# A change to a kernel

A Trainium2 kernel in raw Bass. Each change is traced through the code before it is run; then its result is given, and at the end why.

## The inputs

From the reference program:

~~~python
kernel_name = 'mk_macaron_d2_jaxref_r4_6c9dce'
~~~

The reference program's inputs, by name, type and shape:

~~~text
L0_attn_x: float32 [2, 2048, 256]
L0_attn_W_in: float32 [256, 512]
L0_attn_conv_w: float32 [256, 1, 3]
L0_attn_W_B: float32 [256, 16]
L0_attn_W_C: float32 [256, 16]
L0_attn_W_delta: float32 [256, 256]
L0_attn_delta_base: float32 [256]
L0_attn_W_tau: float32 [256, 256]
L0_attn_A_log: float32 [256, 16]
L0_attn_W_out: float32 [256, 256]
L0_ffn_w_gate: float32 [704, 256]
L0_ffn_w_up: float32 [704, 256]
L0_ffn_w_down: float32 [256, 704]
L1_attn_W_qkv: float32 [256, 3072]
L1_attn_W_o1: float32 [1024, 256]
L1_attn_W_o2: float32 [256, 256]
L1_attn_gamma: float32 [256]
L1_ffn_Wg: float32 [256, 16]
L1_ffn_bg: float32 [16]
L1_ffn_W1: float32 [16, 256, 1024]
L1_ffn_b1: float32 [16, 1024]
L1_ffn_W2: float32 [16, 1024, 256]
L1_ffn_b2: float32 [16, 256]
~~~

## The kernel

This version passes the check below. Parts that the changes do not touch are left out, as marked.

~~~python
from contextlib import ExitStack
import numpy as np
import concourse.bass as bass
from concourse import mybir
F32 = mybir.dt.float32
BF16 = mybir.dt.bfloat16
F16 = mybir.dt.float16
I32 = mybir.dt.int32
U32 = mybir.dt.uint32
ALU = mybir.AluOpType
ACT = mybir.ActivationFunctionType
AX = mybir.AxisListType
P = 128
D = 256
KD = D // P
BATCH, SEQ = 2, 2048
TOK = BATCH * SEQ
NT = TOK // P
GRP = 512
NG = TOK // GRP
GT = GRP // P
LN_EPS = 1e-5
FFN = 704
FT = -(-FFN // P)
# ... lines 25 to 27 left out
        self.eng, self.sem, self.base, self.n = eng, sem, 0, 0
# ... lines 29 to 47 left out
PRIMED = 1
def prime(eng, *sems):
    for sem in sems:
        eng.sem_inc(sem, PRIMED)
# ... lines 52 to 65 left out
        block = ctx.enter_context(nc.Block())
        @block.gpsimd
        def _(pool):
            pool.memset(ident[:, :], 0.0).then_inc(zeroed, 1)
            pool.wait_ge(zeroed, 1)
            pool.affine_select(out=ident[:, :], in_=ident[:, :], compare_op=ALU.not_equal, fill=1.0,
                               base=0, pattern=[[-1, P]], channel_multiplier=1).then_inc(filled, 1)
            pool.wait_ge(filled, 1)
NORM_STEPS_DVE = 8
def norm_stats(nc, ctx, name):
    sb = lambda n, s: ctx.enter_context(nc.sbuf_tensor(f"{name}_{n}", s, F32))
    sem = lambda n: nc.alloc_semaphore(name=f"{name}_{n}")
# ... lines 78 to 82 left out
def norm_vector(nc, dve, X, n, tiles=(0, NT)):
# ... lines 84 to 115 left out
    c.link(dve.tensor_reduce(amax, blocks(src), AX.X, ALU.max, apply_absolute_value=True))
# ... lines 117 to 124 left out
def fp4_scaled(eng, y, scale, dst, nb, parts=P):
# ... lines 126 to 131 left out
def ffn_weights(nc, ident, wg_dram, wu_dram, wd_dram, parked):
    sizes = [min(P, FFN - r * P) for r in range(FT)]
    with ExitStack() as ctx:
        sb = lambda n, s: ctx.enter_context(nc.sbuf_tensor(n, s, F32))
        sem = lambda n: nc.alloc_semaphore(name=n)
# ... lines 137 to 144 left out
        loaded, quant, turn, copied, chain, stored, cleared = map(
            sem, ("w_loaded", "w_quantised", "w_turned_s", "w_copied", "w_chain", "w_stored", "w_cleared"))
        block = ctx.enter_context(nc.Block())
# ... lines 148 to 156 left out
        def _(sp):
            for w, dram in enumerate((wg_dram, wu_dram)):
                full = (FT - 1) * P
                sp.dma_start(w_in[:, w * FT * D:(w * FT + FT - 1) * D].rearrange("p (r d) -> p r d", d=D),
                             dram[0:full, :].rearrange("(r p) d -> p r d", p=P)).then_inc(loaded, 16)
                sp.dma_start(w_in[0:sizes[-1], (w * FT + FT - 1) * D:(w + 1) * FT * D],
                             dram[full:FFN, :]).then_inc(loaded, 16)
            sp.dma_start(wd_in[:, :].rearrange("p (r f) -> p r f", f=FFN),
                         wd_dram.rearrange("(r p) f -> p r f", p=P)).then_inc(loaded, 16)
            sp.wait_ge(copied, len(jobs))
            sp.dma_start(parked[:, 0:KD * 2 * FFN], wguT[:, :]).then_inc(stored, 16)
            sp.dma_start(parked[:, KD * 2 * FFN:], wdT[:, :]).then_inc(stored, 16)
            sp.wait_ge(stored, 32)
        @block.vector
        def _(dve):
            c = Chain(dve, chain)
            dve.memset(wdT[:, (FT - 1) * D:FT * D], 0.0).then_inc(cleared, 1)
            dve.wait_ge(loaded, 5 * 16)
            for n, (src, first, width, size, _) in enumerate(lots):
                if n >= 2:
                    dve.wait_ge(turn, turned_by(n - 2))
                dst = wq[0:size, (n % 2) * FULL:(n % 2) * FULL + width]
                fp4(dve, c, src[0:size, first:first + width], dst, y, step, amax, scale, inv, width // QB, size)\
                    .then_inc(quant, 1)
                dve.wait_ge(quant, n + 1)
        @block.tensor
        def _(pe):
            for j, (n, kind, r, size, width, at) in enumerate(jobs):
                pe.wait_ge(quant, n + 1)
                if j >= 2:
                    pe.wait_ge(copied, j - 1)
                for c in range(-(-width // P)):
                    cols = min(P, width - c * P)
                    first = (n % 2) * FULL + at + c * P
                    last = pe.transpose(turned[j % 2][0:cols, c * P:c * P + size], wq[0:size, first:first + cols],
                                        ident[0:size, 0:size])
                last.then_inc(turn, 1)
        @block.scalar
        def _(act):
            act.wait_ge(cleared, 1)
            for j, (n, kind, r, size, width, at) in enumerate(jobs):
                act.wait_ge(turn, j + 1)
                for c in range(-(-width // P)):
                    cols = min(P, width - c * P)
                    if kind == "gu":
                        w, rt = divmod(r, FT)
                        dst = wguT[0:cols, c * 2 * FFN + w * FFN + rt * P:c * 2 * FFN + w * FFN + rt * P + size]
                    else:
                        dst = wdT[0:cols, c * D + r * P:c * D + (r + 1) * P]
                    last = act.copy(dst, turned[j % 2][0:cols, c * P:c * P + size])
                last.then_inc(copied, 1)
            act.wait_ge(copied, len(jobs))
# ... lines 209 to 216 left out
def ffn(nc, X, ident, parked, name):
# ... lines 218 to 220 left out
    with ExitStack() as ctx:
        sb = lambda n, s: ctx.enter_context(nc.sbuf_tensor(f"{name}_{n}", s, F32))
        ps = lambda n: ctx.enter_context(nc.psum_tensor(f"{name}_{n}", [P, 512], F32))
        sem = lambda n: nc.alloc_semaphore(name=f"{name}_{n}")
        norm = norm_stats(nc, ctx, name)
        wguT, wdT = sb("wguT", [P, KD * 2 * FFN]), sb("wdT", [P, FT * D])
        w_loaded = sem("w_loaded")
# ... lines 228 to 235 left out
        xn_ready, rounded, xq_ready, hq_ready, x_turned, xT_ready, gate_ready, up_ready, silu_ready, h_taken, \
            h_turned, hT_ready, out_ready, added, chain = map(sem, (
                "xn_ready", "rounded", "xq_ready", "hq_ready", "x_turned", "xT_ready", "gate_ready", "up_ready",
                "silu_ready", "h_taken", "h_turned", "hT_ready", "out_ready", "added", "chain"))
        block = ctx.enter_context(nc.Block())
# ... lines 241 to 243 left out
        def _(sp):
            sp.dma_start(wguT[:, :], parked[:, 0:KD * 2 * FFN]).then_inc(w_loaded, 16)
            sp.dma_start(wdT[:, :], parked[:, KD * 2 * FFN:]).then_inc(w_loaded, 16)
# ... lines 247 to 287 left out
        def _(pool):
            def slot(t, b, has_x, has_h):
                pool.wait_ge(rounded, t + 3)
                if has_x:
                    wait_unless_first(pool, x_turned, t + 1)
                    fp4_scaled(pool, inputs(y, b), scale[:, b * NB + NH:(b + 1) * NB], inputs(q, b), NB - NH)\
                        .then_inc(xq_ready, 1)
                if has_h:
                    wait_unless_first(pool, h_turned, t - 1)
                    fp4_scaled(pool, hidden(y, b), scale[:, b * NB:b * NB + NH], hidden(q, b), NH)\
                        .then_inc(hq_ready, 1)
            ffn_slots(pool, slot)
# ... lines 300 to 360 left out
def load_x(nc, X, x_dram):
    with ExitStack() as ctx:
        x_loaded = nc.alloc_semaphore(name="x_loaded")
        block = ctx.enter_context(nc.Block())
        @block.sync
        def _(sp):
            sp.dma_start(X[:, :].rearrange("p (t d) -> p t d", d=D),
                         x_dram.rearrange("b (t p) d -> p (b t) d", p=P)).then_inc(x_loaded, 16)
            sp.wait_ge(x_loaded, 16)
# ... lines 370 to 372 left out
        block = ctx.enter_context(nc.Block())
        @block.sync
        def _(sp):
            sp.dma_start(out.rearrange("b (t p) d -> p (b t) d", p=P),
                         X[:, :].rearrange("p (t d) -> p t d", d=D)).then_inc(x_stored, 16)
            sp.wait_ge(x_stored, 16)
S_N = 16
CHUNKS = SEQ // GRP
EPS_BAR = 1e-6
def mamba(nc, X, ident, dram, name="mix"):
    with ExitStack() as outer:
        keep = lambda n, s, dt=F32: outer.enter_context(nc.sbuf_tensor(f"{name}_{n}", s, dt))
# ... lines 385 to 389 left out
        A = keep("A", [P, KD * S_N])
# ... lines 391 to 395 left out
def mamba_project(nc, X, ident, dram, val, gate, mean, rstd, name):
    with ExitStack() as ctx:
        sb = lambda n, s: ctx.enter_context(nc.sbuf_tensor(f"{name}_{n}", s, F32))
        ps = lambda n: ctx.enter_context(nc.psum_tensor(f"{name}_{n}", [P, 512], F32))
        sem = lambda n: nc.alloc_semaphore(name=f"{name}_{n}")
# ... lines 401 to 406 left out
        w_loaded, xn_ready, x_turned, xT_ready, z_ready, z_taken, kept = map(
            sem, ("w_loaded", "xn_ready", "x_turned", "xT_ready", "z_ready", "z_taken", "stats_kept"))
        block = ctx.enter_context(nc.Block())
        @block.sync
        def _(sp):
            sp.dma_start(w_in[:, :].rearrange("p (c n) -> p c n", c=KD),
                         dram["W_in"].rearrange("(c p) n -> p c n", p=P)).then_inc(w_loaded, 16)
# ... lines 414 to 473 left out
def mamba_delta(nc, dram, val, u, BC, A, w_out, name):
    with ExitStack() as ctx:
        sb = lambda n, s: ctx.enter_context(nc.sbuf_tensor(f"{name}_{n}", s, F32))
        ps = lambda n: ctx.enter_context(nc.psum_tensor(f"{name}_{n}", [P, 512], F32))
        sem = lambda n: nc.alloc_semaphore(name=f"{name}_{n}")
# ... lines 479 to 495 left out
        block = ctx.enter_context(nc.Block())
        @block.sync
        def _(sp):
            parts = lambda ap: ap.rearrange("(c p) n -> p c n", p=P)
            halves = lambda t: t[:, :].rearrange("p (c n) -> p c n", c=KD)
            for dst, src in ((halves(conv_w), dram["conv_w"].rearrange("(c p) o k -> p c (o k)", p=P)),
                             (halves(w_delta), parts(dram["W_delta"])), (halves(w_tau), parts(dram["W_tau"])),
                             (halves(w_out), parts(dram["W_out"])), (halves(a_log), parts(dram["A_log"])),
                             (base[:, :], dram["delta_base"].rearrange("(c p) -> p c", p=P)),
                             (halves(w_bc)[:, :, 0:S_N], parts(dram["W_B"])),
                             (halves(w_bc)[:, :, S_N:2 * S_N], parts(dram["W_C"]))):
                sp.dma_start(dst, src, allow_slow_non_contiguous=True).then_inc(w_loaded, 16)
# ... lines 508 to 619 left out
def mamba_scan(nc, X, ident, delta, gate, du, BC, A, w_out, mean, rstd, name):
    W = KD * GRP
    AHEAD = 2
    with ExitStack() as ctx:
        sb = lambda n, s: ctx.enter_context(nc.sbuf_tensor(f"{name}_{n}", s, F32))
        ps = lambda n: ctx.enter_context(nc.psum_tensor(f"{name}_{n}", [P, 512], F32))
        sem = lambda n: nc.alloc_semaphore(name=f"{name}_{n}")
# ... lines 627 to 637 left out
        set_up, b_ready, c_ready, bars_ready, pair_ready, factors, input_ready, scanned, hc_ready, summed, \
            yg_ready, out_ready, added, chain, xn_chain, pool_chain, expm1_ready, inverse_ready, b_copied = map(sem, (
# ... lines 640 to 642 left out
        block = ctx.enter_context(nc.Block())
# ... lines 644 to 650 left out
        def _(pool):
            prime(pool, *[input_ready] * AHEAD)
            c = Chain(pool, pool_chain)
            def body(g, last):
                for n in range(S_N):
                    b, unit = n % 2, g * S_N + n
# ... lines 657 to 675 left out
        def _(act):
            act.wait_ge(set_up, 1)
            def body(g, last):
                x = [delta[:, bass.ds(g * GRP + m * TOK, GRP)] for m in range(KD)]
                for n in range(S_N):
                    b, unit = n % 2, g * S_N + n
# ... lines 682 to 688 left out
                    for m in range(KD):
                        done = act.activation(cols(a_bar, b, m), x[m], ACT.Exp, scale=a(m, A))
# ... lines 691 to 695 left out
        def _(dve):
# ... lines 697 to 704 left out
            def make_input(g, n):
                b, unit = n % 2, g * S_N + n
# ... lines 707 to 718 left out
            def recur(g, n):
                b, unit = n % 2, g * S_N + n
# ... lines 721 to 730 left out
                for m in range(KD):
                    at = m * S_N + n
                    dve.tensor_copy(state[:, at:at + 1], hs[:, (m + 1) * GRP - 1:(m + 1) * GRP])
                    done = dve.tensor_tensor(cols(hc, b, m), cols(hs, 0, m), c_ps[b][:, :], ALU.mult)
# ... lines 735 to 747 left out
            def body(g, last, out_of_before):
# ... lines 749 to 760 left out
                for m in range(KD):
                    done = dve.tensor_tensor(cols(yg, 0, m), y_ps[m][:, :],
# ... lines 763 to 772 left out
        def _(pe):
# ... lines 774 to 780 left out
            def body(g, last):
                pe.wait_ge(yg_ready, PRIMED + g)
                for n in range(S_N):
                    unit = g * S_N + n
# ... lines 785 to 789 left out
                    for m in range(KD):
                        done = pe.matmul(y_ps[m][:, :], ident[:, :], cols(hc, n % 2, m),
# ... lines 792 to 798 left out
                for j in range(GT):
                    for c in range(KD):
                        done = pe.matmul(out_ps[j // 2][:, (j % 2) * D:(j % 2 + 1) * D],
# ... lines 802 to 813 left out
def moe(nc, X, ident, dram, name):
    slots_in = nc.dram_tensor(f"{name}_slots_in", (TOK, D), F32, kind="Internal").ap()
    slots_out = nc.dram_tensor(f"{name}_slots_out", (TOK, D), F32, kind="Internal").ap()
    with ExitStack() as outer:
        keep = lambda n, s, dt=F32: outer.enter_context(nc.sbuf_tensor(f"{name}_{n}", s, dt))
# ... lines 819 to 824 left out
        w_loaded = [ksem("w_loaded0"), ksem("w_loaded1")]
# ... lines 826 to 837 left out
def moe_route(nc, X, ident, dram, wide, weight, put, get, slots_in, load_expert, name):
    NE = NT * EXPERTS
    with ExitStack() as ctx:
        sb = lambda n, s, dt=F32: ctx.enter_context(nc.sbuf_tensor(f"{name}_{n}", s, dt))
        ps = lambda n: ctx.enter_context(nc.psum_tensor(f"{name}_{n}", [P, 512], F32))
        sem = lambda n: nc.alloc_semaphore(name=f"{name}_{n}")
# ... lines 844 to 852 left out
        before, ones = sb("before", [P, P], BF16), sb("ones", [P, P], BF16)
# ... lines 854 to 865 left out
        block = ctx.enter_context(nc.Block())
        @block.sync
        def _(sp):
            sp.dma_start(wg[:, :].rearrange("p (c e) -> p c e", c=KD),
                         dram["Wg"].rearrange("(c p) e -> p c e", p=P)).then_inc(w_loaded, 16)
            sp.dma_start(bg[:, :], dram["bg"].rearrange("(a e) -> a e", a=1).to_broadcast([P, EXPERTS]))\
                .then_inc(w_loaded, 16)
            load_expert(sp, 0, 0)
            load_expert(sp, 1, 1)
            sp.wait_ge(zero_set, 1)
            sp.dma_start(slots_in.rearrange("(t p) d -> p t d", p=P),
                         zero[:, :].unsqueeze(1).to_broadcast([P, NT, D])).then_inc(zeroed, 16)
            sp.wait_ge(zeroed, 16)
# ... lines 879 to 984 left out
def moe_experts(nc, ident, w1, w2, b1, b2, w_loaded, load_expert, slots_in, slots_out, name):
    with ExitStack() as ctx:
        sb = lambda n, s: ctx.enter_context(nc.sbuf_tensor(f"{name}_{n}", s, F32))
        ps = lambda n: ctx.enter_context(nc.psum_tensor(f"{name}_{n}", [P, 512], F32))
        sem = lambda n: nc.alloc_semaphore(name=f"{name}_{n}")
# ... lines 990 to 995 left out
        x_loaded = [sem("x_loaded0"), sem("x_loaded1")]
        stored = [sem("stored0"), sem("stored1")]
        x_turned, xT_ready, h_ready, relu_ready, y_ready, y_taken = map(sem, (
            "x_turned", "xT_ready", "h_ready", "relu_ready", "y_ready", "y_taken"))
        block = ctx.enter_context(nc.Block())
# ... lines 1001 to 1005 left out
        def _(sp):
            load_x(sp, 0, 0)
            load_x(sp, 1, 1)
            with sp.Fori(0, EXPERTS // 2 - 1) as k:
                for b in range(2):
                    e = k * 2 + b
                    sp.wait_ge(x_turned, e + 1)
                    load_x(sp, e + 2, b)
                    sp.wait_ge(y_taken, PRIMED + e + 1)
                    load_expert(sp, e + 2, b)
        @block.gpsimd
        def _(pool):
            with pool.Fori(0, EXPERTS // 2) as k:
                for b in range(2):
                    e = k * 2 + b
                    pool.wait_ge(y_taken, PRIMED + e + 1)
                    pool.dma_start(slots_out[bass.ds(e * CAP, CAP), :].rearrange("(s p) d -> p s d", p=P),
                                   y[:, b * CT * D:(b + 1) * CT * D].rearrange("p (s d) -> p s d", d=D))\
                        .then_inc(stored[b], 16)
            for half in stored:
                pool.wait_ge(half, EXPERTS // 2 * 16)
        @block.tensor
        def _(pe):
            prime(pe, h_ready, y_ready)
            def turn(e, b, loads):
                pe.wait_ge(x_loaded[b], loads * 16)
                pe.wait_ge(xT_ready, PRIMED + e)
                for s in range(CT):
                    for c in range(KD):
                        at = (b * CT + s) * D + c * P
                        last = pe.transpose(xT_ps[:, c * CAP + s * P:c * CAP + (s + 1) * P],
                                            x[:, at:at + P], ident[:, :])
                last.then_inc(x_turned, 1)
# ... lines 1039 to 1107 left out
def moe_combine(nc, X, wide, weight, get, slots_out, name):
    PARTS = 4
    with ExitStack() as ctx:
        fetched = [nc.alloc_semaphore(name=f"{name}_fetched{i}") for i in range(PARTS)]
        added = nc.alloc_semaphore(name=f"{name}_added")
        block = ctx.enter_context(nc.Block())
        @block.gpsimd
        def _(pool):
            for t in range(NT):
                pool.indirect_dma_start(wide[:, t * D:(t + 1) * D], None, slots_out,
                                        bass.IndirectOffsetOnAxis(ap=get[:, t:t + 1], axis=0))\
                    .then_inc(fetched[t * PARTS // NT], 16)
        @block.vector
        def _(dve):
            for i in range(PARTS):
                dve.wait_ge(fetched[i], NT // PARTS * 16)
                with dve.Fori(i * NT // PARTS, (i + 1) * NT // PARTS) as t:
                    dve.scalar_tensor_tensor(out=X[:, rows(t)], in0=wide[:, rows(t)], scalar=weight[:, bass.ds(t, 1)],
                                             in1=X[:, rows(t)], op0=ALU.mult, op1=ALU.add).then_inc(added, 1)
            dve.wait_ge(added, NT)
HEADS, HEAD = 16, 64
PAIR = 2 * HEAD
PAIRS = HEADS // 2
INNER = HEADS * HEAD
QT = SEQ // P
SPAN = 1024
# ... lines 1134 to 1136 left out
def rope_tables():
    f = np.float32
    inv_freq = (f(1.0) / f(10000.0) ** (np.arange(0, HEAD, 2, dtype=f) / f(HEAD))).astype(f)
    freqs = np.arange(SEQ, dtype=f)[:, None] * inv_freq[None, :]
# ... lines 1141 to 1143 left out
    return np.ascontiguousarray(np.stack([np.tile(cos, (2, 1)), np.tile(sin, (2, 1))]).astype(f))
def attention(nc, X, ident, dram, rope, name="att"):
    with ExitStack() as outer:
# ... lines 1147 to 1161 stand in the diff
        ps = lambda n: ctx.enter_context(nc.psum_tensor(f"{name}_{n}", [P, 512], F32))
        sem = lambda n: nc.alloc_semaphore(name=f"{name}_{n}")
        w = sb("w", [P, KD * 3 * INNER])
        peak, peaks = sb("peak", [P, KD * 3]), sb("peaks", [P, 3])
        top, diagonal, ones = sb("top", [P, 1]), sb("diagonal", [P, 3]), sb("ones", [P, P])
        turn_ps, spread_ps = ps("turn"), ps("spread")
# ... lines 1168 to 1170 left out
        block = ctx.enter_context(nc.Block())
        @block.sync
        def _(sp):
            for c in range(KD):
                sp.dma_start(w[:, c * 3 * INNER:(c + 1) * 3 * INNER], dram["W_qkv"][c * P:(c + 1) * P, :])\
                    .then_inc(loaded[c], 16)
        @block.vector
        def _(dve):
# ... lines 1179 to 1194 left out
            k.link(dve.tensor_copy(unit[:, :], spread_ps[:, 0:3]))
            k.link(dve.reciprocal(per_unit[:, :], unit[:, :]))
            k.link(dve.tensor_tensor(soft[:, :], unit[:, 0:1], unit[:, 1:2], ALU.mult))
            k.link(dve.tensor_scalar(soft[:, :], soft[:, :], HEAD ** -0.5, None, ALU.mult))
        @block.tensor
        def _(pe):
            pe.wait_ge(peaks_ready, 1)
# ... lines 1202 to 1208 stand in the diff
        ps = lambda n: ctx.enter_context(nc.psum_tensor(f"{name}_{n}", [P, 512], F32))
        sem = lambda n: nc.alloc_semaphore(name=f"{name}_{n}")
# ... lines 1211 to 1218 stand in the diff
            for t in range(QT + 1):
                b = t % 2
                if t < QT:
                    if t >= 2:
                        dve.wait_ge(x_turned, t - 1)
                    dve.tensor_scalar(xn[:, b * D:(b + 1) * D], X[:, (T0 + t) * D:(T0 + t + 1) * D],
                                      norm["mean"][:, T0 + t:T0 + t + 1], norm["rstd"][:, T0 + t:T0 + t + 1],
                                      ALU.subtract, ALU.mult).then_inc(xn_ready, 1)
                if t >= 1:
                    m = t - 1
                    dve.wait_ge(xh_ready, m + 1)
# ... lines 1230 to 1233 left out
                    last.then_inc(xl_ready, 1)
            dve.wait_ge(xl_ready, QT)
        @block.tensor
        def _(pe):
            for t in range(QT):
                b = t % 2
                pe.wait_ge(xn_ready, t + 1)
                if t >= 2:
                    pe.wait_ge(xl_ready, t - 1)
                for c in range(KD):
                    last = pe.transpose(xT_ps[b][:, c * P:(c + 1) * P], xn[:, b * D + c * P:b * D + (c + 1) * P],
                                        ident[:, :])
                last.then_inc(x_turned, 1)
        @block.scalar
        def _(act):
            norm_scalar(nc, act, norm, (T0, T0 + QT))
            for t in range(QT):
                act.wait_ge(x_turned, t + 1)
                for c in range(KD):
                    last = act.copy(xh[:, c * SEQ + t * P:c * SEQ + (t + 1) * P], xT_ps[t % 2][:, c * P:(c + 1) * P])
                last.then_inc(xh_ready, 1)
CH = SEQ // GRP
# ... lines 1256 to 1267 left out
def pieces_of_head():
    pieces = []
    for Q in range(CH):
        pieces += [(Q, [(k, 0, 0), (k + 1, GRP, 0)]) for k in range(0, Q * GT, 2)]
        pieces += [(Q, [(Q * GT, 0, 0), (Q * GT + 1, GRP, 1)]), (Q, [(Q * GT + 2, 0, 2), (Q * GT + 3, 2 * P, 3)])]
    return pieces
SLOTS, PIECES_S = slots_of_head(), pieces_of_head()
# ... lines 1275 to 1287 stand in the diff
    return kind in {-1: (MIDDLE, LATE, LAST, AFTER), 0: (FIRST, MIDDLE, LATE, LAST), 1: (BEFORE, FIRST, MIDDLE, LATE)}[rel]
def has_piece(kind, m):
    return has_pair(kind, 0 if m >= 0 else -1)
# ... lines 1291 to 1293 left out
def side_job(kind, v):
    if v not in SIDE or not has_pair(kind, SIDE[v][2]):
        return None
# ... lines 1297 to 1313 stand in the diff
        sem = lambda n: nc.alloc_semaphore(name=f"{name}_{n}")
        W3 = 3 * KD * PAIR
        cos, sin = sb("cos", [P, SEQ]), sb("sin", [P, SEQ])
        w_pair, wh, wl = sb("w_pair", [P, W3]), sb("wh", [P, W3], F16), sb("wl", [P, W3], F16)
        wo = sb("wo", [P, 2 * D])
# ... lines 1319 to 1330 left out
        prob_high, prob_low = sb("prob_high", [P, 2 * SPAN], F16), sb("prob_low", [P, 2 * SPAN], F16)
        neg_max, max_row = sb("neg_max", [P, 2 * (QT + SB)]), sb("max_row", [QT, 2 * P], F16)
        inv = sb("inv", [P, GT])
        heads, headsT = sb("heads", [P, QT * PAIR]), sb("headsT", [P, 2 * GRP])
        score = [ps("score0", SPAN), ps("score1", SPAN)]
        peek_ps, o_ps, side_ps = ps("peek", SPAN), ps("o"), ps("side")
# ... lines 1337 to 1346 stand in the diff
        block = ctx.enter_context(nc.Block())
        MASKS, Q_STACKS, K_STACKS, CROSSINGS = 6, 4, 6, 4
        qk_count = lambda p, i: p * QK_JOBS + i
        v_count = lambda p, i: p * V_JOBS + i
        turn_count = lambda p, i: p * TURN_JOBS + i
        out_count = lambda p, i: p * OUT_JOBS + i + PRIMED
# ... lines 1353 to 1363 left out
        def rotate(eng, c, t, i, kind):
# ... lines 1365 to 1368 left out
            eng.wait_ge(crossed_over[r], crossed_count(p, i))
            eng.tensor_tensor(raw[:, ring], raw[:, ring], cos[:, at], ALU.mult).then_inc(rope_step, 1)
            c.n += 1
            c.link(eng.tensor_tensor(crossed[:, ring], crossed[:, ring], sin[:, at], ALU.mult))
            c.link(eng.tensor_tensor(raw[:, ring], raw[:, ring], crossed[:, ring], ALU.add), (tables, 32))
            if kind != BEFORE or i >= 2:
                wait_apart(eng, stacked[r], stacked_count(p, i), (tables, 32))
            c.link(eng.tensor_scalar(high(r), raw[:, ring], 1.0, None, ALU.mult))
            eng.tensor_tensor(low16(r), raw[:, ring], high(r), ALU.subtract).then_inc(roped, 1)
# ... lines 1378 to 1390 stand in the diff
                    for i in range(QK_JOBS):
                        if i + 1 < QK_JOBS:
# ... lines 1393 to 1412 stand in the diff
                if not isinstance(p, int):
                    used, there = sp.to_reg(used), sp.to_reg(there)
                wait_unless_first(sp, scored, used)
                sp.wait_ge(stacked[0], there)
                sp.dma_start(q_shift[h][0:HEAD, :], q_both[h][0:HEAD, b * SEQ:(b + 1) * SEQ]).then_inc(shifted[h], 16)
            def cross(t, i):
                ring = slice(i % 2 * GRP, (i % 2 + 1) * GRP)
                sp.wait_ge(raw_ready, qk_count(t + 1, i + 1))
# ... lines 1421 to 1423 left out
            def stack(t, b, i, kind):
# ... lines 1425 to 1430 left out
                sp.wait_ge(roped, ready)
# ... lines 1432 to 1444 left out
        def _(pool):
            pool.memset(mask16[:, :], 0.0).then_inc(masks, 1)
            pool.memset(maskT16[:, :], 0.0).then_inc(masks, 1)
            pool.tensor_copy(ident16[:, :], ident[:, :]).then_inc(masks, 1)
            pool.memset(v_cols[:, :, ONE:ONE + 1], 1.0).then_inc(masks, 1)
            pool.wait_ge(masks, 4)
            pool.affine_select(out=mask16[:, :], in_=mask16[:, :], compare_op=ALU.is_ge, fill=MASKED, base=0,
                               pattern=[[-1, P]], channel_multiplier=1).then_inc(masks, 1)
            pool.affine_select(out=maskT16[:, :], in_=maskT16[:, :], compare_op=ALU.is_ge, fill=MASKED, base=0,
                               pattern=[[1, P]], channel_multiplier=-1).then_inc(masks, 1)
# ... lines 1455 to 1461 stand in the diff
                    for i in range(QK_JOBS):
                        rotate(pool, cr, t, i, kind)
                if kind in (BEFORE, FIRST, MIDDLE):
                    split_weights(t + 2)
            def split_weights(p):
                cw.start(p * W_STEPS)
                if not (isinstance(p, int) and p == 0):
                    pool.wait_ge(v_projected, v_count(p, 0))
                wait_apart(pool, w_loaded, (p + 1) * 3 * 16, (masks, MASKS))
                for w in range(3):
                    mine = w_pair[:, w * KD * PAIR:(w + 1) * KD * PAIR]
                    ins = pool.tensor_scalar(mine, mine, per_unit[:, w:w + 1], None, ALU.mult)
                    if w < 2:
                        ins.then_inc(w_step, 1)
                        cw.n += 1
                cw.link(ins, (masks, MASKS))
                cw.link(pool.tensor_scalar(wh[:, :], w_pair[:, :], 1.0, None, ALU.mult))
                pool.tensor_tensor(wl[:, :], w_pair[:, :], wh[:, :], ALU.subtract).then_inc(w_split, 1)
                assert cw.n == W_STEPS
            in_turns(pool, turn)
        @block.tensor
        def _(pe):
# ... lines 1484 to 1490 stand in the diff
                    if v >= 2 and has_piece(kind, v - 2) or v < 2 and has_piece(kind, -1):
                        weigh(t, b, v - 2)
                    peek_at = slot_at(kind, v)
                    if peek_at:
                        peek(t, b, *peek_at)
                    job = side_job(kind, v)
                    if job:
                        side(t, b, *job)
            def side(t, b, job, before):
                if before:
                    what, i, rel = before
                    p = t + rel
                    if what == "qk":
                        pe.wait_ge(raw_ready, qk_count(p, i + 1))
                    elif what == "v":
                        pe.wait_ge(v_ready, v_count(p, i + 1))
                    elif what == "mrow":
                        pe.wait_ge(row_ready, head_count(p, i) + 1)
                    elif what == "turn":
                        pe.wait_ge(hT_ready, turn_count(p, i + 1))
                    else:
                        pe.wait_ge(added, out_count(p, i + 1))
                what, i, rel = job
                p = t + rel
# ... lines 1515 to 1520 stand in the diff
                        pe.matmul(side_ps[:, :], wh[:, cols], xh[:, tokens], start=(c == 0), stop=False)
                        pe.matmul(side_ps[:, :], wh[:, cols], xl[:, tokens], start=False, stop=False)
                        last = pe.matmul(side_ps[:, :], wl[:, cols], xh[:, tokens], start=False, stop=(c == KD - 1))
                    last.then_inc(qk_projected, 1)
                elif what == "v":
                    for j in range(GT):
                        out = side_ps[:, j * P:(j + 1) * P]
# ... lines 1528 to 1533 left out
                    last.then_inc(v_projected, 1)
# ... lines 1535 to 1594 left out
            def weigh(t, b, m):
# ... lines 1596 to 1601 left out
                if g == 0:
                    pe.wait_ge(v_ready, v_count(t, V_JOBS))
# ... lines 1604 to 1616 left out
                                     skip_group_check=True)
                last.then_inc(p_done, 1)
            in_turns(pe, turn)
# ... lines 1620 to 1626 stand in the diff
                    if has_piece(kind, v):
                        exponents(t, v)
                    if v in ROW_AT and has_pair(kind, ROW_AT[v][1]):
                        shift_row(t + ROW_AT[v][1], ROW_AT[v][0])
                    job = side_job(kind, v)
                    if job:
                        side(t, b, *job[0])
# ... lines 1634 to 1638 left out
            def side(t, b, what, i, rel):
                p = t + rel
                if what == "qk":
                    r = i % 2
                    act.wait_ge(qk_projected, qk_count(p, i + 1))
                    wait_unless_first(act, roped, qk_count(p, i - 1))
                    act.copy(raw[:, r * GRP:(r + 1) * GRP], side_ps[:, :]).then_inc(raw_ready, 1)
                elif what == "v":
# ... lines 1647 to 1650 left out
                    act.copy(v_cols[:, at:at + GT * 2, 0:HEAD], side_ps[:, :].rearrange("p (s d) -> p s d", d=HEAD))\
                        .then_inc(v_high, 1)
                elif what == "turn":
                    act.wait_ge(h_turned, turn_count(p, i + 1))
                    act.wait_ge(o_ready, out_count(p, 2 * (i - 1) if i >= 2 else 0))
                    act.copy(headsT[:, i % 2 * GRP:(i % 2 + 1) * GRP], side_ps[:, :]).then_inc(hT_ready, 1)
# ... lines 1657 to 1664 left out
            def exponents(t, m):
                at, width = m % 2 * SPAN, width_of(m)
                act.wait_ge(scored, piece(t, m + 1))
                wait_unless_first(act, low_ready, piece(t, m - 1))
                act.activation(prob[:, at:at + width], score[m % 2][:, 0:width], ACT.Exp, scale=soft[:, 0:1])\
                    .then_inc(expd, 1)
# ... lines 1671 to 1682 stand in the diff
                    if v >= 2 and has_piece(kind, v - 2) or v < 2 and has_piece(kind, -1):
                        take(t, b, v - 2)
                    peek_at = slot_at(kind, v)
                    if peek_at:
                        maximum(t, *peek_at)
                    job = side_job(kind, v)
                    if job:
                        side(t, b, kind, *job[0])
# ... lines 1691 to 1728 left out
            def side(t, b, kind, what, i, rel):
# ... lines 1730 to 1733 left out
                elif what == "v":
                    at = (1 - b) * QT * 2 + i * GT * 2
                    dve.wait_ge(v_high, v_count(p, i + 1))
# ... lines 1737 to 1739 left out
                elif what == "mrow":
                    dve.wait_ge(min_turned, head_count(p, i) + 1)
                    wait_unless_first(dve, shifted[i], shift_count(p))
                    dve.tensor_scalar(max_row[:, i * P:(i + 1) * P], side_ps[0:QT, 0:P], 1.0 / SHIFT_UNIT, None,
                                      ALU.mult).then_inc(row_ready, 1)
                elif what == "out":
# ... lines 1746 to 1755 stand in the diff
        ps = lambda n: ctx.enter_context(nc.psum_tensor(f"{name}_{n}", [P, 512], F32))
        sem = lambda n: nc.alloc_semaphore(name=f"{name}_{n}")
        wo2, gamma = sb("wo2", [P, KD * D]), sb("gamma", [P, D])
        shift = sb("shift", [P, QT])
        r, rT = sb("r", [P, 2 * D]), sb("rT", [P, 2 * D])
        y = sb("y", [P, QT * D])
        stats, mv, std, eps = sb("stats", [P, 6 * QT]), sb("mv", [P, 2 * QT]), sb("std", [P, QT]), sb("eps", [P, 1])
        rT_ps, y_ps = [ps("rT0"), ps("rT1")], [ps("y0"), ps("y1")]
        w_loaded, r_ready, r_turned, rT_ready, y_ready, y_taken, stats_ready, mv_ready, std_ready, chain, added, shift_ready, \
            y_normed, y_scaled = map(sem, ("w_loaded", "r_ready", "r_turned", "rT_ready", "y_ready", "y_taken", "stats_ready", "mv_ready",
                  "std_ready", "chain", "added", "shift_ready", "y_normed", "y_scaled"))
        block = ctx.enter_context(nc.Block())
        @block.sync
        def _(sp):
            sp.dma_start(wo2[:, :].rearrange("p (c n) -> p c n", c=KD),
# ... lines 1771 to 1778 stand in the diff
                act.activation(r[:, b * D:(b + 1) * D], acc[:, rows(t)], ACT.Relu).then_inc(r_ready, 1)
            def second(t, b):
                act.wait_ge(r_turned, t + 1)
                if not (isinstance(t, int) and t < 2):
                    act.wait_ge(y_ready, PRIMED + t - 1)
# ... lines 1784 to 1854 left out
def macaron(nc, dram, rope, out):
    with ExitStack() as ctx:
        keep = lambda n, s: ctx.enter_context(nc.sbuf_tensor(n, s, F32))
        X, ident = keep("X", [P, NT * D]), keep("ident", [P, P])
        of = lambda prefix: {k[len(prefix):]: ap for k, ap in dram.items() if k.startswith(prefix)}
        parked = nc.dram_tensor("ffn_weights_parked", (P, KD * 2 * FFN + FT * D), F32, kind="Internal").ap()
# ... lines 1861 to 1889 left out
~~~

## The check

Each version is built for the chip and then run in the instruction-level simulator with its race detector on. The run must end, and the outputs must be finite and agree with the reference within bounds. A version can fail by a data race, a semaphore race, a deadlock, NaN or inf, wrong values, a read of memory that it has not written, or a refusal by the build. The simulator fills memory that was never written with NaN and refuses most reads of bytes that still belong to an earlier tile.

## Change 1, to the kernel above

~~~diff
--- before.py
+++ after.py
@@ -1147,15 +1147,18 @@
         keep = lambda n, s, dt=F32: outer.enter_context(nc.sbuf_tensor(f"{name}_{n}", s, dt))
         unit, per_unit, soft = keep("unit", [P, 3]), keep("per_unit", [P, 3]), keep("soft", [P, 1])
         attention_units(nc, ident, dram, unit, per_unit, soft, name + "_units")
-        for b in range(BATCH):
-            with ExitStack() as ctx:
-                acc = ctx.enter_context(nc.sbuf_tensor(f"{name}_acc{b}", [P, QT * D], F32))
-                with ExitStack() as inner:
-                    xh, xl = (inner.enter_context(nc.sbuf_tensor(f"{name}_{n}{b}", [P, KD * SEQ], F16))
-                              for n in ("xh", "xl"))
-                    attention_norm(nc, X, ident, xh, xl, b, f"{name}_in{b}")
-                    attention_heads(nc, ident, dram, rope, xh, xl, unit, per_unit, soft, acc, f"{name}_b{b}")
-                attention_out(nc, X, ident, dram, acc, b, f"{name}_out{b}")
+        x_parked = nc.dram_tensor(f"{name}_x_parked", (2, P, KD * SEQ), F16, kind="Internal").ap()
+        acc_parked = nc.dram_tensor(f"{name}_acc_parked", (P, QT * D), F32, kind="Internal").ap()
+        acc = keep("acc", [P, QT * D])
+        with ExitStack() as inner:
+            xh, xl = (inner.enter_context(nc.sbuf_tensor(f"{name}_{n}", [P, KD * SEQ], F16)) for n in ("xh", "xl"))
+            for b in reversed(range(BATCH)):
+                attention_norm(nc, X, ident, xh, xl, b, f"{name}_in{b}", x_parked if b == 1 else None)
+            attention_heads(nc, ident, dram, rope, xh, xl, unit, per_unit, soft, acc, x_parked, acc_parked, name + "_b")
+        earlier = keep("earlier", [P, QT * D])
+        fetched = nc.alloc_semaphore(name=f"{name}_fetched")
+        attention_out(nc, X, ident, dram, acc, 1, f"{name}_out1", (earlier, acc_parked, fetched))
+        attention_out(nc, X, ident, dram, earlier, 0, f"{name}_out0", None, fetched)
 def attention_units(nc, ident, dram, unit, per_unit, soft, name):
     with ExitStack() as ctx:
         sb = lambda n, s: ctx.enter_context(nc.sbuf_tensor(f"{name}_{n}", s, F32))
@@ -1202,7 +1205,7 @@
             pe.transpose(turn_ps[0:3, 0:P], peaks[:, :], ident[:, :]).then_inc(turned, 1)
             pe.wait_ge(diagonal_ready, 1)
             pe.matmul(spread_ps[:, 0:3], ones[0:3, :], diagonal[0:3, :], start=True, stop=True).then_inc(spread, 1)
-def attention_norm(nc, X, ident, xh, xl, batch, name):
+def attention_norm(nc, X, ident, xh, xl, batch, name, parked):
     T0 = batch * QT
     with ExitStack() as ctx:
         sb = lambda n, s: ctx.enter_context(nc.sbuf_tensor(f"{name}_{n}", s, F32))
@@ -1211,8 +1214,18 @@
         norm = norm_stats(nc, ctx, name)
         xn = sb("xn", [P, 2 * D])
         xT_ps = [ps(f"xT{i}") for i in range(2)]
-        xn_ready, x_turned, xh_ready, xl_ready = map(sem, ("xn_ready", "x_turned", "xh_ready", "xl_ready"))
+        xn_ready, x_turned, xh_ready, xl_ready, stored = map(sem, ("xn_ready", "x_turned", "xh_ready", "xl_ready", "stored"))
         block = ctx.enter_context(nc.Block())
+        if parked is not None:
+            @block.sync
+            def _(sp):
+                for g in range(CH):
+                    sp.wait_ge(xl_ready, (g + 1) * GT)
+                    at = slice(g * GRP, (g + 1) * GRP)
+                    for i, x in enumerate((xh, xl)):
+                        chunk = lambda ap: ap.rearrange("p (c n) -> p c n", c=KD)[:, :, at]
+                        sp.dma_start(chunk(parked[i]), chunk(x[:, :])).then_inc(stored, 16)
+                sp.wait_ge(stored, CH * 2 * 16)
         @block.vector
         def _(dve):
             norm_vector(nc, dve, X, norm, (T0, T0 + QT))
@@ -1275,13 +1288,14 @@
 NH = len(PIECES_S)
 assert len(SLOTS) == NH
 STEPS = 2 * NH
+STREAM = BATCH * PAIRS
 LEAD = STEPS * 3 // 5
 QK_JOBS, V_JOBS, TURN_JOBS, OUT_JOBS = 2 * CH, CH, CH, QT // 2
 BEFORE, FIRST, MIDDLE, LATE, LAST, AFTER = range(6)
-SIDE = {0: ("qk", 0, 1), 2: ("qk", 1, 1), 3: ("turn", 3, -1), 4: ("qk", 2, 1), 5: ("out", 6, -1), 6: ("out", 7, -1),
-        7: ("qk", 3, 1), 9: ("qk", 4, 1), 12: ("qk", 5, 1), 14: ("qk", 6, 1), 16: ("mrow", 1, 0), 17: ("qk", 7, 1),
-        19: ("v", 0, 1), 20: ("v", 1, 1), 21: ("v", 2, 1), 22: ("v", 3, 1), 25: ("turn", 0, 0), 26: ("out", 0, 0),
-        27: ("out", 1, 0), 29: ("turn", 1, 0), 30: ("out", 2, 0), 31: ("out", 3, 0), 35: ("turn", 2, 0),
+SIDE = {0: ("qk", 0, 1), 3: ("qk", 1, 1), 4: ("turn", 3, -1), 5: ("out", 6, -1), 6: ("qk", 2, 1), 7: ("out", 7, -1),
+        9: ("qk", 3, 1), 12: ("qk", 4, 1), 15: ("qk", 5, 1), 16: ("mrow", 1, 0), 18: ("qk", 6, 1), 21: ("qk", 7, 1),
+        22: ("v", 0, 1), 23: ("v", 1, 1), 24: ("v", 2, 1), 25: ("turn", 0, 0), 26: ("out", 0, 0), 27: ("out", 1, 0),
+        28: ("v", 3, 1), 29: ("turn", 1, 0), 30: ("out", 2, 0), 31: ("out", 3, 0), 35: ("turn", 2, 0),
         36: ("mrow", 0, 1), 37: ("out", 4, 0), 38: ("out", 5, 0)}
 ROW_AT = {18: (1, 0), 38: (0, 1)}
 def has_pair(kind, rel):
@@ -1297,17 +1311,26 @@
     earlier = [SIDE[u] for u in sorted(SIDE) if u < v and has_pair(kind, SIDE[u][2])]
     before = {BEFORE: None, FIRST: ("mrow", 0, 0)}.get(kind, ("out", 5, -1))
     return SIDE[v], ([before] + earlier)[-1]
+def is_pair(p, which):
+    return isinstance(p, int) and p == which
 def in_turns(eng, turn):
-    turn(-1, 1, BEFORE)
-    turn(0, 0, FIRST)
+    turn(-1, 1, BEFORE, 0)
+    turn(0, 0, FIRST, 0)
     with eng.Fori(0, (PAIRS - 4) // 2) as kk:
-        turn(kk * 2 + 1, 1, MIDDLE)
-        turn(kk * 2 + 2, 0, MIDDLE)
-    turn(PAIRS - 3, 1, MIDDLE)
-    turn(PAIRS - 2, 0, LATE)
-    turn(PAIRS - 1, 1, LAST)
-    turn(PAIRS, 0, AFTER)
-def attention_heads(nc, ident, dram, rope, xh, xl, unit, per_unit, soft, acc, name):
+        turn(kk * 2 + 1, 1, MIDDLE, 0)
+        turn(kk * 2 + 2, 0, MIDDLE, 0)
+    turn(PAIRS - 3, 1, MIDDLE, 0)
+    turn(PAIRS - 2, 0, MIDDLE, 0)
+    turn(PAIRS - 1, 1, MIDDLE, 0)
+    turn(PAIRS, 0, MIDDLE, 0)
+    with eng.Fori(0, (PAIRS - 4) // 2) as kk:
+        turn(kk * 2 + PAIRS + 1, 1, MIDDLE, PAIRS)
+        turn(kk * 2 + PAIRS + 2, 0, MIDDLE, PAIRS)
+    turn(STREAM - 3, 1, MIDDLE, PAIRS)
+    turn(STREAM - 2, 0, LATE, PAIRS)
+    turn(STREAM - 1, 1, LAST, PAIRS)
+    turn(STREAM, 0, AFTER, PAIRS)
+def attention_heads(nc, ident, dram, rope, xh, xl, unit, per_unit, soft, acc, x_parked, acc_parked, name):
     with ExitStack() as ctx:
         sb = lambda n, s, dt=F32: ctx.enter_context(nc.sbuf_tensor(f"{name}_{n}", s, dt))
         ps = lambda n, w=512: ctx.enter_context(nc.psum_tensor(f"{name}_{n}", [P, w], F32))
@@ -1337,10 +1360,10 @@
         o_cols = o_ps[:, 0:GT * (HEAD + 1)].rearrange("p (i e) -> p i e", e=HEAD + 1)
         crossed_over, stacked, shifted = ([sem(f"{n}{r}") for r in range(2)]
                                           for n in ("crossed_over", "stacked", "shifted"))
-        w_loaded, tables, wo_loaded, masks, unit_rows, w_step, w_split, qk_projected, raw_ready, rope_step, roped, v_projected, v_high, \
+        w_loaded, tables, x_loaded, acc_stored, wo_loaded, masks, unit_rows, w_step, w_split, qk_projected, raw_ready, rope_step, roped, v_projected, v_high, \
             v_ready, peeked, maxed, min_ready, min_turned, row_ready, scored, expd, high_ready, low_ready, p_done, \
             inv_ready, o_taken, h_turned, hT_ready, o_ready, added = map(sem, (
-                "w_loaded", "tables", "wo_loaded", "masks", "unit_rows", "w_step", "w_split", "qk_projected", "raw_ready", "rope_step",
+                "w_loaded", "tables", "x_loaded", "acc_stored", "wo_loaded", "masks", "unit_rows", "w_step", "w_split", "qk_projected", "raw_ready", "rope_step",
                 "roped", "v_projected", "v_high", "v_ready", "peeked", "maxed", "min_ready", "min_turned", "row_ready",
                 "scored", "expd", "high_ready", "low_ready", "p_done", "inv_ready", "o_taken", "h_turned", "hT_ready",
                 "o_ready", "added"))
@@ -1378,13 +1401,13 @@
             assert c.n == ROPE_STEPS
         @block.sync
         def _(sp):
-            def turn(t, b, kind):
+            def turn(t, b, kind, done):
                 if kind == BEFORE:
-                    load_weights(0)
+                    load_weights(0, 0)
                     sp.dma_start(cos[:, :], rope[0]).then_inc(tables, 16)
                     sp.dma_start(sin[:, :], rope[1]).then_inc(tables, 16)
                 if has_pair(kind, 0):
-                    load_out_weights(t, b)
+                    load_out_weights(t, b, t % PAIRS if isinstance(t, int) else t - done)
                     spread_queries(t, b, 1)
                 if has_pair(kind, 1):
                     cross(t, 0)
@@ -1393,20 +1416,27 @@
                             cross(t, i + 1)
                         stack(t, b, i, kind)
                         if i == 5 and kind != LATE:
-                            load_weights(t + 2)
+                            load_weights(t + 2, (t + 2) % PAIRS if isinstance(t, int) else t + 2 - done)
                     spread_queries(t + 1, 1 - b, 0)
-            def load_weights(p):
+                if is_pair(t, PAIRS - 2):
+                    sp.wait_ge(v_projected, v_count(PAIRS, 0))
+                    for i, x in enumerate((xh, xl)):
+                        sp.dma_start(x[:, :], x_parked[i]).then_inc(x_loaded, 16)
+                if is_pair(t, PAIRS):
+                    sp.wait_ge(added, out_count(PAIRS, 0))
+                    sp.dma_start(acc_parked, acc[:, :]).then_inc(acc_stored, 16)
+            def load_weights(p, n):
                 wait_unless_first(sp, w_split, p)
                 for w in range(3):
                     sp.dma_start(w_pair[:, w * KD * PAIR:(w + 1) * KD * PAIR].rearrange("p (c n) -> p c n", c=KD),
-                                 dram["W_qkv"][:, bass.ds(p * PAIR + w * INNER, PAIR)]
+                                 dram["W_qkv"][:, bass.ds(n * PAIR + w * INNER, PAIR)]
                                  .rearrange("(c p) n -> p c n", p=P)).then_inc(w_loaded, 16)
-            def load_out_weights(t, b):
+            def load_out_weights(t, b, n):
                 before, used = (sp.to_reg(t * 16), sp.to_reg(out_count(t - 1, 0))) if not isinstance(t, int) else \
                     (t * 16, out_count(t - 1, 0))
                 wait_unless_first(sp, wo_loaded, before)
                 wait_unless_first(sp, o_ready, used)
-                sp.dma_start(wo[:, b * D:(b + 1) * D], dram["W_o1"][bass.ds(t * PAIR, PAIR), :])\
+                sp.dma_start(wo[:, b * D:(b + 1) * D], dram["W_o1"][bass.ds(n * PAIR, PAIR), :])\
                     .then_inc(wo_loaded, 16)
             def spread_queries(p, b, h):
                 used, there = piece(p - 1, (h + 1) * NH), q_count(p + 1, 0)
@@ -1455,7 +1485,7 @@
             pool.wait_ge(masks, MASKS)
             W_STEPS = 4
             cw, cr = Chain(pool, w_step), Chain(pool, rope_step)
-            def turn(t, b, kind):
+            def turn(t, b, kind, done):
                 if kind == BEFORE:
                     split_weights(0)
                 if kind in (FIRST, MIDDLE, LATE):
@@ -1484,7 +1514,7 @@
             prime(pe, o_ready)
             pe.wait_ge(masks, MASKS)
             pe.wait_ge(unit_rows, 2)
-            def turn(t, b, kind):
+            def turn(t, b, kind, done):
                 for v in range(STEPS):
                     if has_piece(kind, v):
                         scores(t, b, v)
@@ -1515,6 +1545,8 @@
                 if what == "qk":
                     if i == 0:
                         pe.wait_ge(w_split, p + 1)
+                        if is_pair(p, PAIRS):
+                            pe.wait_ge(x_loaded, 2 * 16)
                     for c in range(KD):
                         tokens = slice(c * SEQ + i // 2 * GRP, c * SEQ + (i // 2 + 1) * GRP)
                         cols = slice((i % 2 * KD + c) * PAIR, (i % 2 * KD + c + 1) * PAIR)
@@ -1620,7 +1652,7 @@
         @block.scalar
         def _(act):
             act.wait_ge(masks, MASKS)
-            def turn(t, b, kind):
+            def turn(t, b, kind, done):
                 for v in range(STEPS):
                     if has_piece(kind, v - 1):
                         high_part(t, v - 1)
@@ -1671,12 +1703,12 @@
             in_turns(act, turn)
         @block.vector
         def _(dve):
-            dve.memset(acc[:, :], 0.0).then_inc(added, PRIMED)
+            prime(dve, added)
             for h in range(2):
                 dve.memset(k_low[h][HEAD:HEAD + 1, :], SHIFT_UNIT).then_inc(unit_rows, 1)
             dve.wait_ge(tables, 32)
             cr = Chain(dve, rope_step)
-            def turn(t, b, kind):
+            def turn(t, b, kind, done):
                 for v in range(STEPS):
                     if has_piece(kind, v - 1):
                         low_part(t, v - 1)
@@ -1746,10 +1778,15 @@
                     dve.wait_ge(o_ready, out_count(p, i + 1))
                     dve.wait_ge(added, out_count(p, 0))
                     at = slice(i * 2 * D, (i + 1) * 2 * D)
-                    dve.tensor_tensor(acc[:, at], acc[:, at], side_ps[:, :], ALU.add).then_inc(added, 1)
+                    if is_pair(p, 0) or is_pair(p, PAIRS):
+                        if i == 0 and is_pair(p, PAIRS):
+                            dve.wait_ge(acc_stored, 16)
+                        dve.tensor_copy(acc[:, at], side_ps[:, :]).then_inc(added, 1)
+                    else:
+                        dve.tensor_tensor(acc[:, at], acc[:, at], side_ps[:, :], ALU.add).then_inc(added, 1)
             in_turns(dve, turn)
-            dve.wait_ge(added, out_count(PAIRS, 0))
-def attention_out(nc, X, ident, dram, acc, batch, name):
+            dve.wait_ge(added, out_count(STREAM, 0))
+def attention_out(nc, X, ident, dram, acc, batch, name, fetch=None, fetched=None):
     T0 = batch * QT
     with ExitStack() as ctx:
         sb = lambda n, s: ctx.enter_context(nc.sbuf_tensor(f"{name}_{n}", s, F32))
@@ -1771,8 +1808,12 @@
                          dram["W_o2"].rearrange("(c p) n -> p c n", p=P)).then_inc(w_loaded, 16)
             sp.dma_start(gamma[:, :], dram["gamma"].rearrange("(a d) -> a d", a=1).to_broadcast([P, D]))\
                 .then_inc(w_loaded, 16)
+            if fetch:
+                sp.dma_start(fetch[0][:, :], fetch[1]).then_inc(fetch[2], 16)
         @block.scalar
         def _(act):
+            if fetched is not None:
+                act.wait_ge(fetched, 16)
             def first(t, b):
                 if not (isinstance(t, int) and t < 2):
                     act.wait_ge(r_turned, t - 1)
~~~

### Trace

1. Hunks in order.
 - `attention`: the two per-batch passes become one. `acc` is kept outside, `x_parked` and `acc_parked` are DRAM, `earlier` is a second [P, 4096] F32 buffer, and `fetched` is a semaphore.
 - `attention_norm`: takes `parked`, and SP stores xh and xl by chunk, counted on `stored`.
 - `STREAM` = 16, and the `SIDE` steps move.
 - `is_pair` is added. `in_turns` gets `done` and runs turns -1 to 16, with turns 1..4 and 9..12 in `Fori` loops.
 - `attention_heads`: semaphores `x_loaded` and `acc_stored` are added.
 - SP: weight indices are taken modulo PAIRS; x is reloaded after turn 6 and acc is stored in turn 8.
 - PE: a wait on `x_loaded` at qk job 0 of pair 8.
 - DVE: the memset of `acc` becomes `prime(dve, added)`, and the out job copies for pairs 0 and 8 and adds otherwise.
 - `attention_out`: an optional fetch by SP and a wait on ACT.

2. Parking of batch 1. Batch 1 is normed first with `x_parked`. For g = 0 SP waits `xl_ready` >= 4, for g = 3 >= 16 = QT. DVE signals `xl_ready` for a tile after waiting on that tile's `xh_ready`, so both halves of a chunk exist. Each g makes two DMAs of 16, in total 4 * 2 * 16 = 128, the final `sp.wait_ge(stored, CH * 2 * 16)`. Batch 0's norm therefore overwrites xh and xl only after the stores have landed. The chunk view keeps the partition in dim 0, so it is a legal DMA pattern.

3. Reload of x. At t = 6, SP waits `v_projected` >= v_count(8, 0) = 32. Pair 7's v jobs run in turn 6 at v = 22, 23, 24, 28, and its qk jobs precede them at v = 0 to 21. The Trainium skill's TensorE page has matmuls complete in program order, so 32 also covers the qk reads of xh and xl. Pair 8's qk 0 runs in turn 7, with p = 8 an int, and `pe.wait_ge(x_loaded, 2 * 16)` holds it until both loads are full. No pair 8 read escapes this.

4. Can that SP wait block PE before v = 28 of turn 6? SP has already run `spread_queries(t + 1, 1 - b, 0)`, tied to `scored` at piece(6, 20). What SP does next, head 1 of pair 7, waits on `scored` through piece(6, 40), so it would have waited longer anyway. No cycle shows.

5. Moved `SIDE` steps. qk 7 goes from v = 17 to 21 and v 3 from 22 to 28. Peeks of pair t+1's head 0 come before its "mrow" at 36, but `SLOTS`, `slot_at` and the peek waits are left out, so whether a peek needs a chunk not yet projected cannot be read. In the printed lines the qk jobs stay in order, and each job waits for its predecessor's evacuation through `earlier`.

6. Weight indices. For t = -1, t + 2 = 1; for loop turns 1..4, t + 2 - 0 = 3..6; t = 5 gives 7, t = 6 gives 8 % 8 = 0, t = 7 gives 1, t = 8 gives 2; turns 9..12 give 3..6; t = 13 gives 7. LATE (14) loads none. The W_o1 index is t or t - 8, in range 0 to 7. These match the pair each turn serves.

7. Storing acc. In turn 8 SP waits `added` >= out_count(8, 0) = 64 + 1 = 65, which is eight out jobs for each of pairs 0..7 plus the prime. Pair 7's jobs 6 and 7 are at v = 5 and 7 of turn 8. DVE's pair 8 job 0 at v = 26 waits `acc_stored` 16. SP's earlier work in turn 8 depends on qk jobs up to v = 21 and on piece(8, 20), all before v = 26 on PE. Ordered, with no printed cycle.

8. Initialisation of `acc`: who writes each column first? The removed line is `dve.memset(acc[:, :], 0.0).then_inc(added, PRIMED)`. Its replacement `prime(dve, added)` only increments. The first write must now be the copy under `is_pair(p, 0)`. An out job i covers `slice(i * 2 * D, (i + 1) * 2 * D)`, 512 columns, so eight jobs make 4096.
 Jobs 0 to 5 have rel 0: at turn 0, t is the int 0, p = 0, and columns 0..3071 are copied.
 Jobs 6 and 7 have rel -1, in `5: ("out", 6, -1)` and `7: ("out", 7, -1)`. For pair 0 they run in turn 1.

9. Is t an int in turn 1? `in_turns` calls `turn(kk * 2 + 1, 1, MIDDLE, 0)` inside `with eng.Fori(0, (PAIRS - 4) // 2) as kk`, two trips. kk is the loop's run-time value: the code itself passes such t through `sp.to_reg` when `not isinstance(t, int)`. So p = kk * 2 + 1 - 1 is an expression, and `return isinstance(p, int) and p == which` is False on the trip kk = 0, although its run-time value is 0. The same body serves pair 2 on kk = 1, so it could hold only one branch.
 The else branch is emitted: `dve.tensor_tensor(acc[:, at], acc[:, at], side_ps[:, :], ALU.add)` with at = 3072..3583 for job 6 and 3584..4095 for job 7. It reads `acc` columns 3072..4095 that nothing has written under that name.

10. What is in those bytes? `acc` is allocated after `attention_units` has closed its ExitStack, so its space may be that function's `w` ([P, 6144] F32) or never used. Neither is `acc` data. The read is of unwritten bytes or of an earlier tensor's bytes, whichever the allocator gives, on every schedule.

11. Pair 8 has the same gap. Its jobs 6 and 7 run in turn 9, `kk * 2 + PAIRS + 1`, again an expression. They add onto batch 0's sums in columns 3072..4095, so batch 1 would also get wrong values there. This comes later.

12. `attention_out`. In out1 SP fetches `acc_parked` into `earlier`, allocated after xh and xl are released, and their last reload was consumed before. In out0 ACT waits `fetched` >= 16 before its first Relu of `earlier`; that count is one DMA. Nothing else printed reads it earlier.

13. Weighing. The parking, reloading and storing are ordered by printed waits. The loss of the zero fill is not covered: for pair 0, out jobs 6 and 7 fall inside the `Fori` body where `is_pair` cannot be true. It is met on every schedule in turn 1, well before the wrong sums of pair 8. If the stale bytes were not refused, the failure would turn into NaN or wrong values. The forecast is a refused read of memory not written as `acc`.

Verdict before the run: it reads memory that it has not written, or goes out of bounds (chance of passing: 4 in 100).

### Result

The version read memory that it had not written, or went out of bounds.

~~~text
RuntimeError: Attempt to read data for sbuf tensor att_acc (id: 151) accessed memory that's potentially conflicting with
  - att_units_w (line 1164, 
~~~

## Trying a fix

Steps 9 to 11 found it: the refused read of `att_acc`, over bytes of `att_units_w` (line 1164; the message is cut there), is step 9's add. Turns 1 and 9 need integer `t`; shifting each loop one turn repairs both pairs and keeps the copies.

~~~diff
--- before.py
+++ after.py
@@ -1317,15 +1317,15 @@
     turn(-1, 1, BEFORE, 0)
     turn(0, 0, FIRST, 0)
+    turn(1, 1, MIDDLE, 0)
     with eng.Fori(0, (PAIRS - 4) // 2) as kk:
-        turn(kk * 2 + 1, 1, MIDDLE, 0)
         turn(kk * 2 + 2, 0, MIDDLE, 0)
-    turn(PAIRS - 3, 1, MIDDLE, 0)
+        turn(kk * 2 + 3, 1, MIDDLE, 0)
     turn(PAIRS - 2, 0, MIDDLE, 0)
     turn(PAIRS - 1, 1, MIDDLE, 0)
     turn(PAIRS, 0, MIDDLE, 0)
+    turn(PAIRS + 1, 1, MIDDLE, PAIRS)
     with eng.Fori(0, (PAIRS - 4) // 2) as kk:
-        turn(kk * 2 + PAIRS + 1, 1, MIDDLE, PAIRS)
         turn(kk * 2 + PAIRS + 2, 0, MIDDLE, PAIRS)
-    turn(STREAM - 3, 1, MIDDLE, PAIRS)
+        turn(kk * 2 + PAIRS + 3, 1, MIDDLE, PAIRS)
     turn(STREAM - 2, 0, LATE, PAIRS)
     turn(STREAM - 1, 1, LAST, PAIRS)
~~~

Turns 1 and 9 now carry integers, so out jobs 6 and 7 of pairs 0 and 8 copy. The loops run turns 2 to 5 and 10 to 13; parity, the number of turn bodies and the weight indices up to 7 stay right. No semaphore count changes. The remaining risk is a fault the refused read hid, above all in the moved `SIDE` steps against the left-out `SLOTS`. A pass is likely. Chance of passing: 82 in 100.

The patched version passed the check.

The pass bears out that pair 0's out jobs 6 and 7 must not add onto columns 3072 to 4095 before anything has set them; for pair 8 the need follows from the code. The patched version was not run on a chip. It cures the fault and gives up nothing: each loop keeps two trips, and the number of emitted turns is unchanged. The hunk for pair 8 was not tested alone. A zero fill in the vector block, ordered before these adds, could also have served; for pair 8 it would also have to come after the wait on `acc_stored`, because those columns hold batch 0's sums until they are stored.

## Why change 1 failed

The test in `is_pair` is evaluated once, when the instructions are emitted. A body under `eng.Fori` therefore holds one branch for all its trips, and an index made from `kk` always takes the `else`. An add may stand there only if an earlier instruction has set its destination to zero or to a sum of the same batch. Before the change, `dve.memset(acc[:, :], 0.0)` did that for every column, in each batch.

By the code a chip would be harmed: it would add old bytes into batch 0's sums, and batch 0's sums into batch 1's (not run).

The trace in hindsight. The forecast was right. Steps 8 and 9 decided it, and both hold. Step 10 offered `w` of `attention_units` as a possible earlier owner; the message confirms it.

Recounted: out_count(8, 0) = 65, v_count(8, 0) = 32, 128 for `stored`; all agree. One slip is in step 4: what SP does next after the new wait and the reload is `load_out_weights` of pair 7, which does not wait on `scored`, and only then head 1 of pair 7. The new wait can therefore delay that load, but pair 7's first out job is at v = 26 of turn 7, so the step's conclusion stands.

Step 5 rested on left-out lines (`SLOTS`, `slot_at`). The patched version keeps the moved `SIDE`, the reload and the store, so its pass settles those doubts for the simulator only. Step 11's second fault is absent from the patched version, where turn 9 has an integer index and pair 8's jobs 6 and 7 copy.

To carry over. When a zero fill is replaced by a first-trip copy chosen by a Python test on the index, list which turn emits each column's first write. A job delayed by one turn can land inside a run-time loop, where a test that asks for a Python integer is False for an index made from the loop's run-time value.
